# A change to a kernel

A Trainium2 kernel in Tile for eight cores. Each change is traced through the code before it is run; then its result is given, and at the end why.

## The inputs

From the reference program:

~~~python
kernel_name = 'mk_hybrid_d1_jaxref_r4_600c7b'
~~~

The reference program's inputs, by name, type and shape, before any split over the cores:

~~~text
L0_attn_a_x: bfloat16 [8, 512, 256]
L0_attn_a_wq: bfloat16 [256, 256]
L0_attn_a_wk: bfloat16 [256, 256]
L0_attn_a_wv: bfloat16 [256, 256]
L0_attn_a_wo: bfloat16 [256, 256]
L0_attn_a_w1: bfloat16 [256, 704]
L0_attn_a_w2: bfloat16 [704, 256]
L0_attn_a_w3: bfloat16 [256, 704]
L0_attn_a_ln1_g: bfloat16 [256]
L0_attn_a_ln1_b: bfloat16 [256]
L0_attn_a_ln2_g: bfloat16 [256]
L0_attn_a_ln2_b: bfloat16 [256]
L0_attn_b_w_q: bfloat16 [256, 256]
L0_attn_b_w_k: bfloat16 [256, 256]
L0_attn_b_w_v: bfloat16 [256, 256]
L0_attn_b_w_o: bfloat16 [256, 256]
L0_ffn_gate_w: bfloat16 [8, 256]
L0_ffn_fc1_w: bfloat16 [8, 1024, 256]
L0_ffn_fc1_b: bfloat16 [8, 1, 1024]
L0_ffn_fc2_w: bfloat16 [8, 1024, 256]
L0_ffn_fc2_b: bfloat16 [8, 1, 256]
~~~

## The kernel

This version passes the check below. Lines that stand in the diff are not repeated here, as marked.

~~~python
import numpy as np
import ml_dtypes
import concourse.bass as bass
import concourse.tile as tile
from concourse import mybir
from concourse.kernels.custom_comms.mesh import tile_mesh_allgather_device
F32 = mybir.dt.float32
# ... lines 8 to 13 stand in the diff
EPS = 1e-5
NEG = -1e30
CORES = [list(range(8))]
def input_shard_spec():
    cores = ("core_a", "core_b", "hbm")
    return {"L0_attn_a_x": (cores, None, None), "L0_ffn_fc1_w": (cores, None, None)}
def _tables():
    hd = 16
    freqs = 1.0 / 10000.0 ** (np.arange(0, hd, 2, dtype=np.float32) / hd)
    ang = np.outer(np.arange(512, dtype=np.float32), freqs)
    c, s = np.cos(ang).T, np.sin(ang).T
    rope = np.zeros((128, 512), np.float32)
    for h in range(4):
        for i in range(8):
            rope[32 * h + 2 * i] = c[i]
            rope[32 * h + 2 * i + 1] = c[i]
            rope[32 * h + 16 + 2 * i] = -s[i]
            rope[32 * h + 16 + 2 * i + 1] = s[i]
    i = np.arange(128)[:, None]
    j = np.arange(128)[None, :]
    ninf = np.float32(NEG)
    prev = np.where(j >= i, 0.0, ninf)
    cur = np.where(j <= i, 0.0, ninf)
    allm = np.full((128, 128), ninf)
    mq0 = np.concatenate([allm, cur, prev, cur], 1)
    mq1 = np.concatenate([prev, cur, prev, cur], 1)
    mk = np.concatenate([cur.T, prev.T, cur.T, prev.T], 1)
    masks = np.concatenate([mq0, mq1, mk], 1).astype(ml_dtypes.bfloat16)
    dm = np.zeros((128, 128), np.float32)
    for h in range(4):
        for r in range(16):
            dm[32 * h + r, 32 * h + r] = 1
            dm[32 * h + 16 + r, 32 * h + r] = 1
    ident = np.eye(128, dtype=np.float32)
    triu = np.triu(np.ones((128, 128), np.float32), 1)
    bfc = np.concatenate([ident, dm, triu, np.ones((128, 128))], 1).astype(ml_dtypes.bfloat16)
    onesrow = np.zeros((128, 1), np.float32)
    onesrow[16::32] = 64.0
    before = (np.arange(8)[None, :] < np.arange(8)[:, None]).astype(np.float32)
    return rope, masks, bfc, np.concatenate([ident, onesrow], 1), before
def kernel(tc, ins, outs):
    nc = tc.nc
    PE, V, A, G = nc.tensor, nc.vector, nc.scalar, nc.gpsimd
    rope_np, masks_np, bfc_np, fc_np, before_np = _tables()
    rope_d = nc.inline_tensor(rope_np, name="t_rope")
    masks_d = nc.inline_tensor(masks_np, name="t_masks")
    bfc_d = nc.inline_tensor(bfc_np, name="t_bfc")
    fc_d = nc.inline_tensor(fc_np, name="t_fc")
    before_d = nc.inline_tensor(before_np, name="t_before")
    pid = nc.sync.partition_id()
    with (
        tc.sbuf_pool(name="const", bufs=1) as cp,
        tc.sbuf_pool(name="work", bufs=1) as wp,
        tc.psum_pool(name="psS", bufs=3) as ps_s,
        tc.psum_pool(name="psO", bufs=1) as ps_o,
    ):
        def ct(shape, dt, name):
            return cp.tile(shape, dt, name=name)
        def pss():
            return ps_s.tile([128, 2, 512], F32, name="pss")
        turn = [0]
        def pso(which=None):
            if which is None:
                turn[0] ^= 1
                which = turn[0]
            return ps_o.tile([128, 512], F32, name=f"pso{which}")
        x_sb = ct([128, 4, 256], BF, "x_sb")
        nc.sync.dma_start(out=x_sb[:], in_=ins["L0_attn_a_x"][0].rearrange("(t p) d -> p t d", p=128))
        bfc = ct([128, 4, 128], BF, "bfc")
        nc.scalar.dma_start(out=bfc[:], in_=bfc_d[:, :].rearrange("p (a b) -> p a b", a=4))
        ident, dmat, triu, ones = bfc[:, 0, :], bfc[:, 1, :], bfc[:, 2, :], bfc[:, 3, :]
        fc = ct([128, 129], F32, "fc")
        nc.scalar.dma_start(out=fc[:], in_=fc_d[:, :])
        ident_f, onesrow = fc[:, 0:128], fc[:, 128:129]
        stage = ct([128, 128], BF, "stage")
        V.memset(stage[:], 0.0)
        rows = {}
        at = 0
        nc.scalar.dma_start(out=stage[0:64, :], in_=ins["L0_ffn_fc1_b"][:, 0, :].rearrange("e (t p) -> (e t) p", p=128))
        nc.scalar.dma_start(out=stage[64:80, :], in_=ins["L0_ffn_gate_w"][:, :].rearrange("e (t p) -> (e t) p", p=128))
        for n, nm in enumerate(("ln1_g", "ln1_b", "ln2_g", "ln2_b")):
            nc.scalar.dma_start(out=stage[80 + 2 * n:82 + 2 * n, :],
                                in_=ins["L0_attn_a_" + nm][:].rearrange("(t p) -> t p", p=128))
        def load_kd(name, src, cols):
            t = ct([128, 2, cols], BF, name)
            nc.sync.dma_start(out=t[:], in_=src[:, :].rearrange("(k p) c -> p k c", p=128))
            return t
# ... lines 101 to 107 stand in the diff
        bkn = early[:, 1, :].rearrange("p (g c) -> p g c", g=4)
        nc.scalar.dma_start(out=fc1n, in_=ins["L0_ffn_fc1_w"][0].rearrange("(t p) d -> p t d", p=128))
        rope = ct([128, 512], F32, "rope")
        nc.sync.dma_start(out=rope[:], in_=rope_d[:, :])
        masks = ct([128, 3, 512], BF, "masks")
        nc.sync.dma_start(out=masks[:], in_=masks_d[:, :].rearrange("p (a b) -> p a b", a=3))
        wo = load_kd("wo", ins["L0_attn_a_wo"], 256)
        w1 = load_kd("w1", ins["L0_attn_a_w1"], 704)
        w3 = load_kd("w3", ins["L0_attn_a_w3"], 704)
        w2 = ct([128, 6, 256], BF, "w2")
        nc.sync.dma_start(out=w2[:, 0:5, :], in_=ins["L0_attn_a_w2"][0:640, :].rearrange("(t p) c -> p t c", p=128))
        nc.sync.dma_start(out=w2[0:64, 5, :], in_=ins["L0_attn_a_w2"][640:704, :])
        fc2 = [ct([128, 8, 256], BF, f"fc2_{e}") for e in range(8)]
        for e in range(8):
            nc.sync.dma_start(out=fc2[e][:], in_=ins["L0_ffn_fc2_w"][e].rearrange("(t p) d -> p t d", p=128))
        b2 = ct([8, 256], BF, "b2")
        nc.sync.dma_start(out=b2[:], in_=ins["L0_ffn_fc2_b"][:, 0, :])
        V.memset(bqn, 0.0)
        V.memset(bkn, 0.0)
        for h in range(4):
            for t_, nm in ((bqn, "w_q"), (bkn, "w_k")):
                src = ins["L0_attn_b_" + nm][:, :].rearrange("(g h r) c -> h r g c", h=4, r=16)
                nc.sync.dma_start(out=t_[32 * h:32 * h + 16, :, :], in_=src[h])
        bvn = load_kd("bvn", ins["L0_attn_b_w_v"], 256)
        bon = load_kd("bon", ins["L0_attn_b_w_o"], 256)
        before = ct([128, 8], F32, "before")
        nc.sync.dma_start(out=before[:], in_=before_d[bass.ds(pid, 1), :].to_broadcast([128, 8]))
        ident_h = ct([128, 128], HF, "ident_h")
        V.tensor_copy(ident_h[:], ident)
        ident_h = ident_h[:]
        ident_m = ct([128, 128], BF, "ident_m")
        V.tensor_scalar(ident_m[:], ident, 1.0 / 64.0, None, OP.mult)
        ident_m = ident_m[:]
        neghalf = ct([128, 4], F32, "neghalf")
        V.memset(neghalf[:], -0.5)
        pt = pss()
        ptb = pt[:].rearrange("p a b -> p (a b)").bitcast(BF)
# ... lines 145 to 151 stand in the diff
            done = 0
            while done < n:
                m = min(16, n - done)
                p = pss()
                pb = p[:].rearrange("p a b -> p (a b)").bitcast(BF)
                for i in range(m):
                    PE.transpose(pb[:, i * 128:(i + 1) * 128], blocks[done + i], ident)
                evac(dst[:, done * 128:(done + m) * 128], pb[:, 0:m * 128])
                done += m
        def acopy(o, i):
            A.copy(o, i)
        def vcopy(o, i):
            V.tensor_copy(o, i)
        def ln_stats(src, nm):
            st = wp.tile([128, 4, 6], F32, name="st_" + nm)
            mv = wp.tile([128, 4, 2], F32, name="mv_" + nm)
            for t in range(4):
                V.bn_stats(st[:, t, :], src[:, t, :])
                V.bn_aggr(mv[:, t, :], st[:, t, :])
            return mv
        def rsqrt_eps(v, nm):
            ve = wp.tile([128, 4], F32, name="ve_" + nm)
            V.tensor_scalar(ve[:], v, EPS, None, OP.add)
            r = wp.tile([128, 4], F32, name="r_" + nm)
            G.tensor_tensor(r[:], ve[:], neghalf[:], OP.pow)
            return r
        def normed(dst, src, mv, r):
            for t in range(4):
                V.tensor_scalar(dst[:, t, :], src[:, t, :], mv[:, t, 0:1], r[:, t:t + 1], OP.subtract, OP.mult)
        def to_T(src, evac2):
            for k in range(2):
                p = pso()
                pb = p[:].bitcast(HF)
                for t in range(4):
                    PE.transpose(pb[:, t * 128:(t + 1) * 128], src[:, t, k * 128:(k + 1) * 128], ident_h)
                evac2(k, pb[:, 0:512])
        zer = ct([128, 272], BF, "zer")
        G.memset(zer[:], 0.0)
        negms = [ct([128, 4, 4, 32], BF, f"negm{i}") for i in range(2)]
        for t_ in negms:
            G.memset(t_[:], 0.0)
# ... lines 193 to 199 stand in the diff
            def max_unit(c, g, hp, u):
                negm = negms[c % 2]
                p = pss()
                if window:
                    for hh in range(2):
                        PE.matmul(p[:, hh, :], ident, masks[:, u, :], start=True, stop=True)
                    for tt in range(2):
                        t = 2 * u + tt
                        for hh in range(2):
                            r0 = 32 * (2 * hp + hh)
                            lo = max(0, t - 1)
                            w = (t + 1 - lo) * 128
                            PE.matmul(p[:, hh, tt * 256 + 256 - w:tt * 256 + 256],
                                      q[r0:r0 + 32, g, t * 128:(t + 1) * 128],
                                      k[r0:r0 + 32, g, lo * 128:(t + 1) * 128],
                                      start=False, stop=True, skip_group_check=True)
                    V.tensor_reduce(negm[:, 2 * u:2 * u + 2, 2 * hp:2 * hp + 2, 16].rearrange("p t h -> p h t"),
                                    p[:].rearrange("p h (t c) -> p h t c", t=2), AX.X, OP.max, negate=True)
                else:
                    for hh in range(2):
                        r0 = 32 * (2 * hp + hh)
                        PE.matmul(p[:, hh, :], q[r0:r0 + 32, g, u * 128:(u + 1) * 128], k[r0:r0 + 32, g, :],
                                  start=True, stop=True)
                    V.tensor_reduce(negm[:, u, 2 * hp:2 * hp + 2, 16], p[:], AX.X, OP.max, negate=True)
            def max_close(c, g, hps):
                negm = negms[c % 2]
# ... lines 226 to 235 stand in the diff
                width = 384 if (window and u == 1) else 512
                if window:
                    for hh in range(2):
                        PE.matmul(p[:, hh, 0:width], ident, masks[:, 2, 0:width], start=True, stop=True)
                    for tt in range(2):
                        s = 2 * u + tt
                        w = min(2, 4 - s) * 128
                        for hh in range(2):
                            r0 = 32 * (2 * hp + hh)
                            PE.matmul(p[:, hh, tt * 256:tt * 256 + w], k[r0:r0 + 32, g, s * 128:(s + 1) * 128],
                                      qa[r0:r0 + 32, g, s * 128:s * 128 + w],
                                      start=False, stop=True, skip_group_check=True)
                else:
                    for hh in range(2):
                        r0 = 32 * (2 * hp + hh)
                        PE.matmul(p[:, hh, :], k[r0:r0 + 32, g, u * 128:(u + 1) * 128], qa[r0:r0 + 32, g, :],
                                  start=True, stop=True)
                A.activation(pr[:, :, 0:width], p[:, :, 0:width], ACT.Exp, scale=0.25)
                pending.append(lambda: pv_unit(g, hp, u, pr))
            def pv_unit(g, hp, u, pr):
                if g not in pos:
                    po = pso(1)
                    pos[g] = po[:, 0:272].rearrange("p (t h c) -> p t h c", t=4, h=4)
                    PE.matmul(po[:, 0:272], ident, zer[:], start=True, stop=True)
                pov = pos[g]
                for hh in range(2):
                    h = 2 * hp + hh
                    if window:
                        jobs = [(t, s, (s % 2) * 256 + (t - s) * 128)
                                for s in (2 * u, 2 * u + 1) for t in (s, s + 1) if t < 4]
                    else:
                        jobs = [(t, u, t * 128) for t in range(4)]
                    for t, s, off in jobs:
                        PE.matmul(pov[:, t, h, :], pr[:, hh, off:off + 128], vaug[:, s, 4 * g + h, :],
                                  start=False, stop=True, skip_group_check=True)
                if hp == 1 and u == (1 if window else 3):
                    rec = wp.tile([128, 4, 4, 1], F32, name="rec", bufs=2)
                    V.reciprocal(rec[:], pov[:, :, :, 16:17])
                    V.tensor_tensor(osb[:, :, 64 * g:64 * g + 64].rearrange("p t (h c) -> p t h c", h=4),
                                    pov[:, :, :, 0:16], rec[:].to_broadcast([128, 4, 4, 16]), OP.mult)
            eq = []
            close = None
            for c in range(len(chunks) + 1):
                mq = []
                if c < len(chunks):
                    g, hps = chunks[c]
                    mq = [(c, g, hp, u) for hp in hps for u in range(2 if window else 4)]
                n = 0
                while mq or eq or close:
# ... lines 285 to 297 stand in the diff
                        pending.pop(0)()
                    if not mq and c < len(chunks) and not close:
                        break
                if c < len(chunks):
                    close = (c,) + chunks[c]
            for f in fills:
                f()
            while pending:
                pending.pop(0)()
            return osb
        def project_out(osb, wo_, nm):
            oT = wp.tile([128, 2, 512], HF, name="oT_")
            to_T(osb, lambda k, pb: A.copy(oT[:, k, :], pb))
            p = pss()
            pv = p[:].rearrange("p a (b c) -> p (a b) c", b=2)
            for t in range(4):
                for k in range(2):
                    PE.matmul(pv[:, t, :], oT[:, k, t * 128:(t + 1) * 128], wo_[:, k, :], start=(k == 0), stop=(k == 1))
            return pv
        def vproj(xT, w, nm):
            vaug = wp.tile([128, 4, 16, 17], HF, name="vaug_")
            G.memset(vaug[:, :, :, 16:17], 1.0)
            p = pss()
            pv = p[:].rearrange("p a (b c) -> p (a b) c", b=2)
            for t in range(4):
                for k in range(2):
                    PE.matmul(pv[:, t, :], xT[:, k, t * 128:(t + 1) * 128], w[:, k, :], start=(k == 0), stop=(k == 1))
            for t in range(4):
                A.copy(vaug[:, t, :, 0:16], pv[:, t, :].rearrange("p (h c) -> p h c", h=16))
            return vaug
        transposes(fc1t, [fc1n[:, i // 2, (i % 2) * 128:(i % 2) * 128 + 128] for i in range(16)], acopy)
        fc1a = ct([128, 8, 2048], BF, "fc1a")
        tile_mesh_allgather_device(tc, fc1a[:], fc1t, "R p f -> S p R f", replica_groups=CORES)
        fc1 = [fc1a[:, e, :].rearrange("p (a b) -> p a b", a=16) for e in range(8)]
        def pad_w(src, nm):
            t = ct([128, 2, 16, 32], BF, nm)
            for k in range(2):
                s = src[:, k, :].rearrange("p (h c) -> p h c", h=16)
                G.tensor_copy(t[:, k, :, 0:16], s)
                s2 = src[:, k, :].rearrange("p (h i two) -> p h i two", h=16, two=2)
                d2 = t[:, k, :, 16:32].rearrange("p h (i two) -> p h i two", two=2)
                G.tensor_copy(d2[:, :, :, 0], s2[:, :, :, 1])
                G.tensor_copy(d2[:, :, :, 1], s2[:, :, :, 0])
            return t
        wqp = pad_w(wq, "wqp")
        wkp = pad_w(wk, "wkp")
        mv = ln_stats(x_sb, "a")
        var = mv[:, :, 1]
        r1 = rsqrt_eps(var, "a1")
        v2 = wp.tile([128, 4], F32, name="v2")
        V.tensor_tensor(v2[:], r1[:], r1[:], OP.mult)
        V.tensor_tensor(v2[:], v2[:], var, OP.mult)
        r2 = rsqrt_eps(v2[:], "a2")
        V.tensor_tensor(r2[:], r2[:], r1[:], OP.mult)
        ln0 = ct([128, 4, 256], F32, "ln0")
        normed(ln0, x_sb, mv, r1)
        xa = wp.tile([128, 4, 256], HF, name="xa")
        normed(xa, x_sb, mv, r2)
        xaT = wp.tile([128, 2, 512], HF, name="xaT")
        to_T(xa, lambda k, pb: V.tensor_scalar(xaT[:, k, :], pb, svec[:, 80 + k:81 + k], svec[:, 82 + k:83 + k],
                                               OP.mult, OP.add))
        qa_ = wp.tile([128, 4, 512], HF, name="q_a")
        ka_ = wp.tile([128, 4, 512], HF, name="k_a")
        rtmp = {}
        def raw(g):
            p = pss()
            for i, w in enumerate((wqp, wkp)):
                for k in range(2):
                    PE.matmul(p[:, i, :], w[:, k, 4 * g:4 * g + 4, :].rearrange("p a b -> p (a b)"), xaT[:, k, :],
                              start=(k == 0), stop=(k == 1))
            rtmp[g] = wp.tile([128, 2, 512], HF, name="rtmp", bufs=2)
            V.tensor_tensor(rtmp[g][:], p[:], rope[:].unsqueeze(1).to_broadcast([128, 2, 512]), OP.mult)
        def rot(g):
            p = pss()
            for i in range(2):
                PE.matmul(p[:, i, :], dmat, rtmp[g][:, i, :], start=True, stop=True)
            A.copy(qa_[:, g, :], p[:, 0, :])
            A.activation(ka_[:, g, :], p[:, 1, :], ACT.Identity, bias=onesrow)
        raw(0)
        raw(1)
        rot(0)
        va = vproj(xaT, wv, "a")
        rot(1)
        osb = attention("a", qa_, ka_, va, True,
                        [lambda: raw(2), lambda: rot(2), lambda: raw(3), lambda: rot(3)])
# ... lines 383 to 388 stand in the diff
        normed(xf, hres, mv, r)
        xfT = wp.tile([128, 2, 512], HF, name="xaT")
# ... lines 391 to 397 stand in the diff
            p = pss()
# ... lines 399 to 409 stand in the diff
            for ht in range(6):
                m = 128 if ht < 5 else 64
                PE.matmul(pv[:, t, :], hg[0:m, ht, t * 128:(t + 1) * 128], w2[0:m, ht, :], start=(ht == 0), stop=(ht == 5))
# ... lines 413 to 535 stand in the diff
        r = rsqrt_eps(mv[:, :, 1], "b")
        xb = wp.tile([128, 4, 256], HF, name="xa")
        normed(xb, x2, mv, r)
        xbT = wp.tile([128, 2, 512], HF, name="xaT")
        to_T(xb, lambda k, pb: V.tensor_copy(xbT[:, k, :], pb))
        qb_ = wp.tile([128, 4, 512], HF, name="q_a")
        kb_ = wp.tile([128, 4, 512], HF, name="k_a")
        def qk_b(g):
            p = pss()
            for i, w in enumerate((bqT, bkT)):
                for k in range(2):
                    PE.matmul(p[:, i, :], w[:, k, g, :], xbT[:, k, :], start=(k == 0), stop=(k == 1))
            A.copy(qb_[:, g, :], p[:, 0, :])
            A.activation(kb_[:, g, :], p[:, 1, :], ACT.Identity, bias=onesrow)
        qk_b(0)
        vb = vproj(xbT, bvT[:].rearrange("p a b c -> p a (b c)"), "b")
        osb = attention("b", qb_, kb_, vb, False, [lambda: qk_b(1), lambda: qk_b(2), lambda: qk_b(3)])
# ... lines 553 to 564 stand in the diff
~~~

## The check

Each version is built for the chip and then run in the instruction-level simulator with its race detector on. The run must end, and the outputs must be finite and agree with the reference within bounds. A version can fail by a data race, a semaphore race, a deadlock, NaN or inf, wrong values, a read of memory that it has not written, or a refusal by the build. The simulator fills memory that was never written with NaN and refuses most reads of bytes that still belong to an earlier tile. Tile gives a tile its slot at its first write; tiles of one tag take their slots in the order in which the code first writes them, while other ready work may be reordered; a deadlock over slots is found when the kernel is built.

## Change 1, to the kernel above

~~~diff
--- before.py
+++ after.py
@@ -8,6 +8,7 @@
 BF = mybir.dt.bfloat16
 HF = mybir.dt.float16
 U32 = mybir.dt.uint32
+I32 = mybir.dt.int32
 ACT = mybir.ActivationFunctionType
 OP = mybir.AluOpType
 AX = mybir.AxisListType
@@ -101,7 +102,8 @@
         wq = load_kd("wq", ins["L0_attn_a_wq"], 256)
         wk = load_kd("wk", ins["L0_attn_a_wk"], 256)
         wv = load_kd("wv", ins["L0_attn_a_wv"], 256)
-        early = wp.tile([128, 8, 1024], BF, name="every")
+        early = wp.tile([128, 2, 8, 512], BF, name="every")
+        early = early[:].rearrange("p a b c -> p (a b c)").rearrange("p (a b) -> p a b", a=8)
         fc1n = early[:, 2:4, :].rearrange("p a (t d) -> p (a t) d", t=4)
         fc1t = early[:, 4:6, :].rearrange("p a b -> p (a b)")
         bqn = early[:, 0, :].rearrange("p (g c) -> p g c", g=4)
@@ -145,7 +147,7 @@
         PE.transpose(ptb[:, 0:128], stage[:], ident)
         svec = ct([128, 128], F32, "svec")
         V.tensor_copy(svec[:], ptb[:, 0:128])
-        gateT = ct([128, 2, 8], F32, "gateT")
+        gateT = ct([128, 2, 8], BF, "gateT")
         V.tensor_copy(gateT[:], svec[:, 64:80].rearrange("p (e k) -> p k e", k=2))
         def transposes(dst, blocks, evac):
             n = len(blocks)
@@ -193,7 +195,7 @@
         def attention(nm, q, k, vaug, window, fills):
             osb = wp.tile([128, 4, 256], HF, name="osb_")
             qa = wp.tile([128, 4, 512], HF, name="qa_")
-            chunks = [(0, [0]), (0, [1]), (1, [0, 1]), (2, [0, 1]), (3, [0]), (3, [1])]
+            chunks = [(g, [hp]) for g in range(4) for hp in range(2)]
             fills = list(fills)
             pos = {}
             pending = []
@@ -226,10 +228,12 @@
                 h0, nh = 2 * hps[0], 2 * len(hps)
                 r0, r1 = 32 * h0, 32 * (h0 + nh)
                 pn = pso(0)
+                PE.matmul(pn[r0:r1, :], ident_h[:, r0:r1], q[:, g, :], start=True, stop=True)
                 for t in range(4):
                     PE.matmul(pn[r0:r1, t * 128:(t + 1) * 128],
-                              negm[:, t, h0:h0 + nh, :].rearrange("p a b -> p (a b)"), ident_m, start=True, stop=True)
-                V.tensor_tensor(qa[r0:r1, g, :], q[r0:r1, g, :], pn[r0:r1, :], OP.add)
+                              negm[:, t, h0:h0 + nh, :].rearrange("p a b -> p (a b)"), ident_m,
+                              start=False, stop=True, skip_group_check=True)
+                A.copy(qa[r0:r1, g, :], pn[r0:r1, :])
             def exp_unit(g, hp, u):
                 p = pss()
                 pr = wp.tile([128, 2, 512], HF, name="prob", bufs=6)
@@ -285,13 +289,15 @@
                     if mq:
                         max_unit(*mq.pop(0))
                         n += 1
+                    late = []
                     if close and (n >= 1 or not mq):
                         max_close(*close)
                         cc, cg, chps = close
-                        eq += [(cg, hp, u) for hp in chps for u in range(2 if window else 4)]
+                        late = [(cg, hp, u) for hp in chps for u in range(2 if window else 4)]
                         close = None
-                    elif eq:
+                    if eq:
                         exp_unit(*eq.pop(0))
+                    eq += late
                     if fills:
                         fills.pop(0)()
                     while len(pending) > 2:
@@ -383,6 +389,13 @@
         pw = project_out(osb, wo, "a")
         hres = ct([128, 4, 256], F32, "hres")
         V.tensor_tensor(hres[:], pw, ln0[:], OP.add)
+        bqT = ct([128, 2, 4, 128], BF, "bqT")
+        bkT = ct([128, 2, 4, 128], BF, "bkT")
+        bvT = ct([128, 2, 2, 128], BF, "bvT")
+        boT = ct([128, 2, 2, 128], BF, "boT")
+        for t_, n_, ng in ((bqT, bqn, 4), (bkT, bkn, 4), (bvT, bvn, 2), (boT, bon, 2)):
+            transposes(t_[:].rearrange("p a b c -> p (a b c)"),
+                       [n_[:, g, k * 128:(k + 1) * 128] for k in range(2) for g in range(ng)], acopy)
         mv = ln_stats(hres, "f")
         r = rsqrt_eps(mv[:, :, 1], "f")
         xf = wp.tile([128, 4, 256], HF, name="xa")
@@ -391,7 +404,7 @@
         to_T(xf, lambda k, pb: V.tensor_scalar(xfT[:, k, :], pb, svec[:, 84 + k:85 + k], svec[:, 86 + k:87 + k],
                                                OP.mult, OP.add))
         xres = ct([128, 4, 256], F32, "xres")
-        V.tensor_tensor(xres[:], hres[:], x_sb[:], OP.add)
+        G.tensor_tensor(xres[:], hres[:], x_sb[:], OP.add)
         hg = wp.tile([128, 6, 512], BF, name="H", bufs=2)
         for ht in range(6):
             m = 128 if ht < 5 else 64
@@ -399,11 +412,13 @@
             for i, w in enumerate((w1, w3)):
                 for k in range(2):
                     PE.matmul(p[0:m, i, :], w[:, k, ht * 128:ht * 128 + m], xfT[:, k, :], start=(k == 0), stop=(k == 1))
-            th = wp.tile([128, 512], F32, name="th")
+            th = wp.tile([128, 512], F32, name="th", bufs=2)
             A.activation(th[0:m, :], p[0:m, 0, :], ACT.Tanh, scale=0.5)
-            u = wp.tile([128, 512], F32, name="u")
+            up = wp.tile([128, 512], BF, name="up", bufs=2)
+            A.copy(up[0:m, :], p[0:m, 1, :])
+            u = wp.tile([128, 512], BF, name="u", bufs=2)
             V.scalar_tensor_tensor(u[0:m, :], th[0:m, :], 1.0, p[0:m, 0, :], OP.add, OP.mult)
-            V.tensor_tensor(hg[0:m, ht, :], u[0:m, :], p[0:m, 1, :], OP.mult)
+            V.tensor_tensor(hg[0:m, ht, :], u[0:m, :], up[0:m, :], OP.mult)
         p = pss()
         pv = p[:].rearrange("p a (b c) -> p (a b) c", b=2)
         for t in range(4):
@@ -413,123 +428,226 @@
         x1 = ct([128, 4, 256], F32, "ln0")
         V.scalar_tensor_tensor(x1[:].rearrange("p a b -> p (a b)"), pv.rearrange("p a b -> p (a b)"), 0.5,
                                xres[:].rearrange("p a b -> p (a b)"), OP.mult, OP.add)
-        bqT = ct([128, 2, 4, 128], BF, "bqT")
-        bkT = ct([128, 2, 4, 128], BF, "bkT")
-        bvT = ct([128, 2, 2, 128], BF, "bvT")
-        boT = ct([128, 2, 2, 128], BF, "boT")
-        for t_, n_, ng in ((bqT, bqn, 4), (bkT, bkn, 4), (bvT, bvn, 2), (boT, bon, 2)):
-            transposes(t_[:].rearrange("p a b c -> p (a b c)"),
-                       [n_[:, g, k * 128:(k + 1) * 128] for k in range(2) for g in range(ng)], vcopy)
-        def moe(xin, nm):
+        lt8 = ct([128, 8, 8], F32, "lt8")
+        G.memset(lt8[:], 1.0)
+        G.affine_select(out=lt8[:], in_=lt8[:], pattern=[[1, 8], [-1, 8]], compare_op=OP.is_gt, fill=0.0, base=0,
+                        channel_multiplier=0)
+        iota = ct([128, 1024], HF, "iota")
+        G.iota(iota[:], [[1, 1024]], base=0, channel_multiplier=0, allow_small_or_imprecise_dtypes=True)
+        iota8 = ct([128, 4, 8], F32, "iota8")
+        G.iota(iota8[:], [[0, 4], [1, 8]], base=0, channel_multiplier=0, allow_small_or_imprecise_dtypes=True)
+        rhs2 = ct([128, 2, 4, 2], HF, "rhs2")
+        G.iota(rhs2[:, :, :, 0], [[0, 2], [128, 4]], base=0, channel_multiplier=1, allow_small_or_imprecise_dtypes=True)
+        engs = (mybir.EngineType.PE, mybir.EngineType.Activation, mybir.EngineType.DVE)
+        shape = {eng: [eng.shape_register(i) for i in range(8)] for eng in (PE, A, V)}
+        def moe(xin, nm, done=None):
             mv = ln_stats(xin, "m" + nm)
             r = rsqrt_eps(mv[:, :, 1], "m" + nm)
             xn = wp.tile([128, 4, 256], F32, name="xn")
+            hi = wp.tile([128, 4, 256], HF, name="xa")
+            lo = wp.tile([128, 4, 256], HF, name="osb_")
             normed(xn, xin, mv, r)
-            xT32 = wp.tile([128, 2, 512], F32, name="xT32")
+            for t in range(4):
+                A.copy(hi[:, t, :], xn[:, t, :])
+            for t in range(4):
+                V.tensor_tensor(lo[:, t, :], xn[:, t, :], hi[:, t, :], OP.subtract)
             xT = wp.tile([128, 2, 512], HF, name="xaT")
-            for k in range(2):
-                p = pso()
-                for t in range(4):
-                    PE.transpose(p[:, t * 128:(t + 1) * 128], xn[:, t, k * 128:(k + 1) * 128], ident_f)
-                A.copy(xT32[:, k, :], p[:])
-                V.tensor_copy(xT[:, k, :], p[:])
+            to_T(hi, lambda k, pb: A.copy(xT[:, k, :], pb))
+            xlo = wp.tile([128, 2, 512], HF, name="oT_")
+            to_T(lo, lambda k, pb: V.tensor_copy(xlo[:, k, :], pb))
             pl = pso()
             for t in range(4):
-                for k in range(2):
-                    PE.matmul(pl[:, t * 8:t * 8 + 8], xT32[:, k, t * 128:(t + 1) * 128], gateT[:, k, :],
-                              start=(k == 0), stop=(k == 1))
+                for i, src in enumerate((xT, xlo)):
+                    for k in range(2):
+                        PE.matmul(pl[:, t * 8:t * 8 + 8], src[:, k, t * 128:(t + 1) * 128], gateT[:, k, :],
+                                  start=(i + k == 0), stop=(i + k == 2))
             lg = wp.tile([128, 4, 8], F32, name="lg")
             V.tensor_copy(lg[:], pl[:, 0:32].rearrange("p (t e) -> p t e", t=4))
             mx = wp.tile([128, 4, 8], F32, name="mx")
             ix = wp.tile([128, 4, 8], U32, name="ix")
             for t in range(4):
                 V.max(mx[:, t, :], lg[:, t, :])
+            for t in range(4):
                 V.max_index(ix[:, t, :], mx[:, t, :], lg[:, t, :])
             ixf = wp.tile([128, 4, 8], F32, name="ixf")
             V.tensor_copy(ixf[:], ix[:])
-            iota8 = wp.tile([128, 4, 8], F32, name="iota8")
-            G.iota(iota8[:], [[0, 4], [1, 8]], base=0, channel_multiplier=0, allow_small_or_imprecise_dtypes=True)
             mk = wp.tile([128, 2, 4, 8], F32, name="mk")
             mkb = wp.tile([128, 2, 4, 8], BF, name="mkb")
             for j in range(2):
-                V.tensor_tensor(mk[:, j, :, :], iota8[:], ixf[:, :, j:j + 1].to_broadcast([128, 4, 8]), OP.is_equal)
-            V.tensor_copy(mkb[:], mk[:])
-            dlt = wp.tile([128, 4], F32, name="dlt")
-            V.tensor_tensor(dlt[:], mx[:, :, 1], mx[:, :, 0], OP.subtract)
-            gt = wp.tile([128, 2, 4], F32, name="gt")
-            A.activation(dlt[:], dlt[:], ACT.Exp)
-            V.tensor_scalar(gt[:, 0, :], dlt[:], 1.0, None, OP.add)
-            V.reciprocal(gt[:, 0, :], gt[:, 0, :])
-            V.tensor_tensor(gt[:, 1, :], dlt[:], gt[:, 0, :], OP.mult)
+                V.tensor_tensor(mkb[:, j, :, :], iota8[:], ixf[:, :, j:j + 1].to_broadcast([128, 4, 8]), OP.is_equal)
+            A.copy(mk[:], mkb[:])
+            pcnt = pso()
+            for t in range(4):
+                PE.matmul(pcnt[:, 0:16], ones, mkb[:, :, t, :], start=(t == 0), stop=(t == 3))
             pc = pso()
             pcv = pc[:, 0:64].rearrange("p (j t e) -> p j t e", j=2, t=4)
             PE.matmul(pc[:, 0:64], triu, mkb[:].rearrange("p j t e -> p (j t e)"), start=True, stop=True)
             for s in range(1, 4):
                 PE.matmul(pcv[:, :, s:4, :], ones, mkb[:, :, 0:4 - s, :], start=False, stop=True, skip_group_check=True)
-            pcnt = pso()
-            for t in range(4):
-                PE.matmul(pcnt[:, 0:16], ones, mkb[:, :, t, :], start=(t == 0), stop=(t == 3))
-            cnt = wp.tile([128, 16], F32, name="cnt" + nm)
-            V.tensor_copy(cnt[:], pcnt[:, 0:16])
+            cnt = wp.tile([128, 2, 8], F32, name="cnt" + nm)
+            V.tensor_copy(cnt[:].rearrange("p j e -> p (j e)"), pcnt[:, 0:16])
             allc = wp.tile([128, 8, 16], F32, name="allc" + nm)
-            tile_mesh_allgather_device(tc, allc[:], cnt[:], "R p f -> S p R f", replica_groups=CORES)
+            tile_mesh_allgather_device(tc, allc[:], cnt[:].rearrange("p j e -> p (j e)"), "R p f -> S p R f",
+                                       replica_groups=CORES)
             loc = wp.tile([128, 2, 4, 8], F32, name="loc")
-            V.tensor_copy(loc[:], pcv)
-            tmpc = wp.tile([128, 16, 8], F32, name="tmpc")
-            V.tensor_tensor(tmpc[:], allc[:].rearrange("p r f -> p f r"),
-                            before[:].unsqueeze(1).to_broadcast([128, 16, 8]), OP.mult)
-            offs = wp.tile([128, 2, 8], F32, name="offs")
-            V.tensor_reduce(offs[:].rearrange("p a b -> p (a b)"), tmpc[:], AX.X, OP.add)
+            A.copy(loc[:], pcv)
             tot = wp.tile([128, 8], F32, name="tot")
-            V.tensor_reduce(tot[:], allc[:, :, 0:8].rearrange("p r f -> p f r"), AX.X, OP.add)
-            V.tensor_tensor(offs[:, 1, :], offs[:, 1, :], tot[:], OP.add)
+            V.tensor_tensor(tot[:], cnt[:, 0, :], cnt[:, 1, :], OP.add)
+            ltot = wp.tile([128, 8, 8], F32, name="ltot")
+            V.tensor_tensor(ltot[:], lt8[:], tot[:].unsqueeze(1).to_broadcast([128, 8, 8]), OP.mult)
+            base = wp.tile([128, 2, 8], F32, name="base")
+            V.tensor_reduce(base[:, 0, :], ltot[:], AX.X, OP.add)
+            V.tensor_tensor(base[:, 1, :], base[:, 0, :], cnt[:, 0, :], OP.add)
+            ci = wp.tile([1, 16], I32, name="ci" + nm)
+            V.tensor_scalar(ci[0:1, 0:8], tot[0:1, :], 1.0, None, OP.max)
+            V.tensor_copy(ci[0:1, 8:16], base[0:1, 0, :])
+            sl = wp.tile([128, 2, 4, 8], F32, name="sl")
             for j in range(2):
-                V.tensor_tensor(loc[:, j, :, :], loc[:, j, :, :],
-                                offs[:, j, :].unsqueeze(1).to_broadcast([128, 4, 8]), OP.add)
-            V.scalar_tensor_tensor(loc[:].rearrange("p a b c -> p (a b c)"), loc[:].rearrange("p a b c -> p (a b c)"),
-                                   1024.0, mk[:].rearrange("p a b c -> p (a b c)"), OP.is_lt, OP.mult)
-            for j in range(2):
-                V.tensor_tensor(loc[:, j, :, :], loc[:, j, :, :],
-                                gt[:, j, :].unsqueeze(2).to_broadcast([128, 4, 8]), OP.mult)
+                V.tensor_tensor(sl[:, j, :, :], loc[:, j, :, :],
+                                base[:, j, :].unsqueeze(1).to_broadcast([128, 4, 8]), OP.add)
+            V.tensor_tensor(sl[:], sl[:], mk[:], OP.mult)
+            slot = wp.tile([128, 2, 4, 1], F32, name="slot")
+            V.tensor_reduce(slot[:, :, :, 0], sl[:], AX.X, OP.add)
+            _, vals = nc.values_load_multi_w_load_instructions(
+                ci[0:1, 0:16], engines=engs, min_val=0, max_val=1024,
+                skip_runtime_bounds_check_because="counts of 512 tokens with two experts each, clamped from below")
+            for eng in (PE, A, V):
+                for i in range(0, 8, 4):
+                    eng.move_shape([shape[eng][e] for e in range(i, i + 4)], [[(1, vals[e])] for e in range(i, i + 4)])
+            big = wp.tile([128, 2, 8, 512], BF, name="every")
+            bigf = big[:].rearrange("p a b c -> p (a b c)")
+            xc = bigf[:, 0:3072].rearrange("p (k s) -> p k s", k=2)
+            yc = bigf[:, 3072:6144].rearrange("p (k s) -> p k s", k=2)
+            ys = bigf[:, 6144:8192].rearrange("p (s d) -> p s d", s=8)
+            G.memset(xc[:, :, 1024:1536], 0.0)
+            hot = [wp.tile([128, 2, 1024], HF, name=n) for n in ("q_a", "k_a", "qa_", "xn")]
+            px = [pss(), pss()]
+            for t in range(4):
+                for j in range(2):
+                    V.tensor_scalar(hot[t][:, j, :], iota[:], slot[:, j, t, :], None, OP.is_equal)
+                srcs = [hot[t][:, 0, :], hot[t][:, 1, :]]
+                if t >= 2:
+                    both = wp.tile([128, 1024], HF, name="prob", bufs=6)
+                    V.tensor_tensor(both[:], srcs[0], srcs[1], OP.add)
+                    srcs = [both[:]]
+                for k in range(2):
+                    for i, sc_ in enumerate(srcs):
+                        for h in range(2):
+                            PE.matmul(px[k][:, h, :], hi[:, t, k * 128:(k + 1) * 128], sc_[:, h * 512:(h + 1) * 512],
+                                      start=(t == 0 and i == 0), stop=(t == 3))
+            for k in range(2):
+                A.copy(xc[:, k, 0:512], px[k][:, 0, :])
+                V.tensor_copy(xc[:, k, 512:1024], px[k][:, 1, :])
             ge = wp.tile([128, 4, 8], F32, name="ge")
-            V.tensor_tensor(ge[:], loc[:, 0, :, :], loc[:, 1, :, :], OP.add)
-            geb = wp.tile([128, 4, 8], BF, name="geb")
-            V.tensor_copy(geb[:], ge[:])
             geT = wp.tile([8, 512], BF, name="geT")
-            pg = pso()
-            pgb = pg[:].bitcast(BF)
-            for t in range(4):
-                PE.transpose(pgb[0:8, t * 128:(t + 1) * 128], geb[:, t, :], ident)
-            V.tensor_copy(geT[:], pgb[0:8, 0:512])
-            acc = ct([128, 4, 256], F32, "hres" if nm == "1" else "ln0")
-            p = pss()
-            pv = p[:].rearrange("p a (b c) -> p (a b) c", b=2)
-            for t in range(4):
-                PE.matmul(pv[:, t, :], geT[:, t * 128:(t + 1) * 128], b2[:], start=True, stop=True)
-            V.tensor_tensor(acc[:], pv, xin[:], OP.add)
-            for e in range(8):
+            gm = [wp.tile([128, 2, 512], HF, name=n, bufs=2) for n in ("rtmp", "rtmp", "th", "th")]
+            sc = wp.tile([128, 8, 2], F32, name="sc")
+            def gates():
+                gt = wp.tile([128, 2, 4], F32, name="gt")
+                dlt = wp.tile([128, 4], F32, name="dlt")
+                V.tensor_tensor(dlt[:], mx[:, :, 1], mx[:, :, 0], OP.subtract)
+                A.activation(dlt[:], dlt[:], ACT.Exp)
+                V.tensor_scalar(gt[:, 0, :], dlt[:], 1.0, None, OP.add)
+                V.reciprocal(gt[:, 0, :], gt[:, 0, :])
+                V.tensor_tensor(gt[:, 1, :], dlt[:], gt[:, 0, :], OP.mult)
+                tmpc = wp.tile([128, 16, 8], F32, name="tmpc")
+                V.tensor_tensor(tmpc[:], allc[:].rearrange("p r f -> p f r"),
+                                before[:].unsqueeze(1).to_broadcast([128, 16, 8]), OP.mult)
+                offs = wp.tile([128, 2, 8], F32, name="offs")
+                V.tensor_reduce(offs[:].rearrange("p a b -> p (a b)"), tmpc[:], AX.X, OP.add)
+                V.tensor_reduce(tot[:], allc[:, :, 0:8].rearrange("p r f -> p f r"), AX.X, OP.add)
+                V.tensor_tensor(offs[:, 1, :], offs[:, 1, :], tot[:], OP.add)
+                for j in range(2):
+                    V.tensor_tensor(loc[:, j, :, :], loc[:, j, :, :],
+                                    offs[:, j, :].unsqueeze(1).to_broadcast([128, 4, 8]), OP.add)
+                V.scalar_tensor_tensor(loc[:].rearrange("p a b c -> p (a b c)"), loc[:].rearrange("p a b c -> p (a b c)"),
+                                       1024.0, mk[:].rearrange("p a b c -> p (a b c)"), OP.is_lt, OP.mult)
+                for j in range(2):
+                    V.tensor_tensor(loc[:, j, :, :], loc[:, j, :, :],
+                                    gt[:, j, :].unsqueeze(2).to_broadcast([128, 4, 8]), OP.mult)
+                gv = wp.tile([128, 2, 4], F32, name="gv")
+                V.tensor_reduce(gv[:], loc[:], AX.X, OP.add)
+                V.tensor_copy(rhs2[:, :, :, 1], gv[:])
+                geb = wp.tile([128, 4, 8], BF, name="geb")
+                V.tensor_tensor(geb[:], loc[:, 0, :, :], loc[:, 1, :, :], OP.add)
+                pg = pss()
+                pgb = pg[:].rearrange("p a b -> p (a b)").bitcast(BF)
+                for t in range(4):
+                    PE.transpose(pgb[0:8, t * 128:(t + 1) * 128], geb[:, t, :], ident)
+                V.tensor_copy(geT[:], pgb[0:8, 0:512])
+                pi = pss()
+                for s in range(8):
+                    for t in range(4):
+                        for j in range(2):
+                            PE.matmul(pi[:, 0, 2 * s:2 * s + 2], hot[t][:, j, s * 128:(s + 1) * 128], rhs2[:, j, t, :],
+                                      start=(t + j == 0), stop=(t == 3 and j == 1))
+                V.tensor_copy(sc[:].rearrange("p s c -> p (s c)"), pi[:, 0, 0:16])
+            def gate_rows(s):
+                V.tensor_scalar(gm[s // 2][:, s % 2, :], iota[:, 0:512], sc[:, s, 0:1], sc[:, s, 1:2], OP.is_equal, OP.mult)
+            def fetch(e):
+                xe = wp.tile([128, 2, 512], BF, name="prob", bufs=6)
+                V.tensor_copy(xe[:], xc[:, :, bass.ds(vals[8 + e], 512)])
+                return xe
+            def up(e, xe):
+                sp, sa, sv = shape[PE][e], shape[A][e], shape[V][e]
                 H = wp.tile([128, 8, 512], BF, name="H", bufs=2)
                 for hp in range(4):
                     p = pss()
                     for i in range(2):
-                        ht = 2 * hp + i
                         for k in range(2):
-                            PE.matmul(p[:, i, :], fc1[e][:, 2 * ht + k, :], xT[:, k, :], start=(k == 0), stop=(k == 1))
+                            PE.matmul(p[:, i, :].shape_from_register(sp), fc1[e][:, 2 * (2 * hp + i) + k, :],
+                                      xe[:, k, :].shape_from_register(sp), start=(k == 0), stop=(k == 1))
                     for i in range(2):
                         ht = 2 * hp + i
                         bias = svec[:, e * 8 + ht:e * 8 + ht + 1]
-                        if ht % 8 < 5:
-                            A.activation(H[:, ht, :], p[:, i, :], ACT.Relu, bias=bias)
+                        if ht in (0, 2, 4, 6, 7):
+                            A.activation(H[:, ht, :].shape_from_register(sa), p[:, i, :].shape_from_register(sa),
+                                         ACT.Relu, bias=bias)
                         else:
-                            V.tensor_scalar(H[:, ht, :], p[:, i, :], bias, 0.0, OP.add, OP.max)
-                p = pss()
-                pv = p[:].rearrange("p a (b c) -> p (a b) c", b=2)
-                for t in range(4):
+                            V.tensor_scalar(H[:, ht, :].shape_from_register(sv), p[:, i, :].shape_from_register(sv),
+                                            bias, 0.0, OP.add, OP.max)
+                return H
+            def down(e, H):
+                sp = shape[PE][e]
+                for k in range(2):
+                    py = pso()
                     for ht in range(8):
-                        PE.matmul(pv[:, t, :], H[:, ht, t * 128:(t + 1) * 128], fc2[e][:, ht, :],
-                                  start=(ht == 0), stop=(ht == 7))
-                for t in range(4):
-                    V.scalar_tensor_tensor(acc[:, t, :], pv[:, t, :], ge[:, t, e:e + 1], acc[:, t, :], OP.mult, OP.add)
+                        PE.matmul(py[:].shape_from_register(sp), fc2[e][:, ht, k * 128:(k + 1) * 128],
+                                  H[:, ht, :].shape_from_register(sp), start=(ht == 0), stop=(ht == 7))
+                    (A.copy if k else V.tensor_copy)(yc[:, k, bass.ds(vals[8 + e], 512)], py[:])
+            xes = {0: fetch(0), 1: fetch(1)}
+            hs = {0: up(0, xes[0])}
+            for e in range(8):
+                if e + 2 < 8:
+                    xes[e + 2] = fetch(e + 2)
+                if e + 1 < 8:
+                    hs[e + 1] = up(e + 1, xes[e + 1])
+                if e == 1:
+                    gates()
+                if 3 <= e < 7:
+                    gate_rows(2 * e - 6)
+                    gate_rows(2 * e - 5)
+                down(e, hs[e])
+            pt = pss()
+            ptb = pt[:].rearrange("p a b -> p (a b)").bitcast(BF)
+            for h in range(2):
+                for s in range(4 * h, 4 * h + 4):
+                    for k in range(2):
+                        PE.transpose(ptb[:, s * 256 + k * 128:s * 256 + k * 128 + 128], yc[:, k, s * 128:(s + 1) * 128],
+                                     ident)
+                (A.copy if h else V.tensor_copy)(ys[:, 4 * h:4 * h + 4, :].rearrange("p s d -> p (s d)"),
+                                                 ptb[:, h * 1024:(h + 1) * 1024])
+            acc = ct([128, 4, 256], F32, "hres" if nm == "1" else "ln0")
+            for t2 in range(2):
+                po = pso()
+                for t in (2 * t2, 2 * t2 + 1):
+                    o = po[:, (t % 2) * 256:(t % 2) * 256 + 256]
+                    PE.matmul(o, geT[:, t * 128:(t + 1) * 128], b2[:], start=True, stop=False)
+                    for s in range(8):
+                        PE.matmul(o, gm[s // 2][:, s % 2, t * 128:(t + 1) * 128], ys[:, s, :], start=False, stop=(s == 7))
+                    V.tensor_tensor(acc[:, t, :], o, xin[:, t, :], OP.add)
+                if done:
+                    done(t2, acc)
             return acc
         x2 = moe(x1, "1")
         mv = ln_stats(x2, "b")
@@ -553,12 +671,14 @@
         pw = project_out(osb, boT[:].rearrange("p a b c -> p a (b c)"), "b")
         x3 = ct([128, 4, 256], F32, "xres")
         V.tensor_tensor(x3[:], pw, x2[:], OP.add)
-        x4 = moe(x3, "2")
-        mine = wp.tile([128, 4, 256], BF, name="xa")
-        V.tensor_copy(mine[:], x4[:])
-        every = wp.tile([128, 8, 1024], BF, name="every")
-        tile_mesh_allgather_device(tc, every[:], mine[:].rearrange("p t d -> p (t d)"), "R p f -> S p R f",
-                                   replica_groups=CORES)
-        for rr in range(8):
-            nc.sync.dma_start(out=outs[0][rr].rearrange("(t p) d -> p t d", p=128),
-                              in_=every[:, rr, :].rearrange("p (t d) -> p t d", t=4))
+        def send(half, acc):
+            mine = wp.tile([128, 512], BF, name="u", bufs=2)
+            every = wp.tile([128, 8, 512], BF, name="H", bufs=2)
+            V.tensor_copy(mine[:], acc[:, 2 * half:2 * half + 2, :].rearrange("p t d -> p (t d)"))
+            tile_mesh_allgather_device(tc, every[:], mine[:], "R p f -> S p R f", replica_groups=CORES)
+            for rr in range(8):
+                eng = nc.sync if rr % 2 else nc.scalar
+                eng.dma_start(
+                    out=outs[0][rr, half * 256:half * 256 + 256, :].rearrange("(t p) d -> p t d", p=128),
+                    in_=every[:, rr, :].rearrange("p (t d) -> p t d", t=2))
+        moe(x3, "2", send)
~~~

### Trace

1. The hunks in order.
   - `I32` is added.
   - `early` becomes `[128, 2, 8, 512]`, tag "every", flattened to the old view.
   - `gateT` becomes BF.
   - `chunks` becomes eight (g, hp) pairs.
   - `max_close` adds q on PE into `pn`, and `A.copy` fills `qa`.
   - The exp queue gains `late`.
   - The `bqT`..`boT` transposes move ahead of the FFN.
   - `xres` goes to G. `th`, `up` and `u` get two slots.
   - `moe` is rewritten: hi/lo logits, local slots, one-hot gather into `xc`, shape registers, `down` into `yc`, scatter through `gm`.
   - The output is sent in halves through `send`, tags "u" and "H".

2. `early`: 2*8*512 = 8192 elements, the same as 8*1024. `early[:, 2:4, :]` and `early[:, 4:6, :]` index the same elements as before. The later tile "every" (`big`) is first written after the `bqn`/`bkn` transposes, which now stand before `moe`. The slot order is sound.

3. `max_close`: does the negm add meet set bits? For hp=1, r0:r1 = 64:128. `PE.matmul(pn[r0:r1, :], ident_h[:, r0:r1], q[:, g, :], start=True...)` writes all 512 columns in those two quadrants. The four `start=False` matmuls then add, which agrees with the Trainium skill's PSUM page on has_written bits. `q[:, g, :]` has all 128 rows written by `A.copy(qa_[:, g, :]...)`, so zero weights meet finite values. Closed.

4. The queue. At c=0 with window, mq has two units and close is None. At c=1, n becomes 1, `max_close` of chunk 0 runs, eq is empty, then eq receives two units. At c=8, mq is empty, close runs, and the older eq drains before `late`. `exp_unit` therefore always follows its `max_close`. The fills put raw(2), rot(2) in c=0 and raw(3), rot(3) in c=1, ahead of g=2 at c=4. For "b", qk_b(1) runs in c=0 and is needed at c=2. Closed.

5. Logits: start only at i+k=0 and stop only at i+k=2, so four matmuls add up per t. `hi` and `lo` are HF, and `gateT` holds values that came from BF input. Each t opens a group only after the previous one is complete, so clearing the bank's bits loses no data.

6. Slots: does every token pair get one place? `lt8` keeps i-j>0, so `base[:,0,e]` is the sum of `tot` over smaller e; j=1 starts after `cnt[:,0,e]`. All 1024 pairs fill 0..1023 exactly. `iota` in HF is exact up to 1023. The bounds for `bass.ds(vals[8 + e], 512)`: at most 1024+512 = 1536, the width of `xc` and `yc`. Columns 1024:1536 of `xc` are zeroed and 0:1024 come from `px`, so `fetch` reads written bytes.

7. `px`: for each k and h, the first matmul is t=0, i=0, in its own bank, and the last is t=3. Tiles `hot` reuse "q_a", "k_a", "qa_", "xn" at 4 KiB each, whose earlier tiles are finished. "prob" takes two `both` tiles, then eight `xe`, each consumed by `up`. "H": `up(e+1)` needs the slot of H e-1, already read by `down(e-1)`. No cycle over slots appears.

8. `up`: the matmuls write the first n columns of `p[:, i, :]`, n being the count held in the register, clamped to at least 1. Relu on A and V reads n columns and writes n columns of H. `down` reads n columns of H. The pieces agree, a token choosing an expert at most once, so n ≤ 512.

9. `down`: `PE.matmul(py[:].shape_from_register(sp), ...)` writes n columns of `py`. The next line is `(A.copy if k else V.tensor_copy)(yc[:, k, bass.ds(vals[8 + e], 512)], py[:])`, which reads all 512. Who wrote columns n..511 of this `py`? It is a fresh `pso()` tile; no memset and no other matmul targets it. Eight experts share 1024 pairs, so n averages 128, and about 384 columns are read without a write under this tile.

10. Could the leftovers be valid, earlier bytes? For pso0, `pn` filled 512 columns, but those belong to an earlier tile. For pso1, earlier writers are `to_T` (512 HF, 256 words), `po[:, 0:272]`, `pl` 0:32, and `pcnt`/`pc` up to 64. Columns 272..511 of pso1 have no writer before the first `down`, unless an expert takes more than 272 tokens. They would be the NaN fill. One of k=0 and k=1 lands on pso1 for every expert, since `down` calls `pso()` twice.

11. Does it reach the output? Expert e+1 starts at base[e]+tot[e], so its copy overwrites the tail of expert e. After e=7 the tail lies at 1024 and beyond, and the transposes read only columns 0..1023. The WAW order holds, since Tile orders the overlapping copies of each k as the code writes them, in expert order. The final values would be right; the read itself remains what the check refuses. On a tracker that took the matmul as covering the whole tile and let NaN pass, nothing would show.

12. Remaining places.
   - `pi` groups are complete before each next start.
   - `gate_rows` at e=3..6 covers rows 0..7, after `gates()` at e=1.
   - `ptb` columns reach 7*256+255 = 2047, the tile's width.
   - In `acc`, the second t starts its group after the first has stopped, and V has the sum intact.
   - `send` uses "H" after H has been read, and its gather ordering rests on left-out library lines.
   - How shape registers are tracked is not printed, and the Trainium skill does not say.

13. Weighing: routing, slots, masks and accumulation come out right on paper. The one access without cover is the full-width copy of `py` in step 9, met at the first `down` in moe "1" on every schedule, whenever n < 512. Under the stated check it is expected to fail as a read of unwritten or earlier-tile PSUM bytes. The doubt is whether that read is caught, since the values are overwritten before use.

Verdict before the run: it reads memory that it has not written, or goes out of bounds (chance of passing: 36 in 100).

### Result

The version read memory that it had not written, or went out of bounds.

~~~text
concourse.bass_interp.WorkerFailure: Worker process crashed during simulation: 1 (exit code 1), 2 (exit code 1), 3 (exit code 1), 4 (exit code 1), 5 (exit code 1), 6 (exit code 1), 7 (exit code 1), 8 (exit code 1)
Worker 1 raised RuntimeError: Attempt to read data for psum tensor pso0_1310 (id: 91) accessed memory that's potentially conflicting with
- pso0_684 (line 80, id: 49)
- pso0_731 (line 80, id: 53)
- pso0_1059 (line 80, 
~~~

## Trying a fix

Step 9 found it. The message's `pso0_1310` is likely the `py` of `down`; bytes past its register-held width still belong to `pso0_684`, `pso0_731` and `pso0_1059`, where the message is cut. Every byte that the 512-wide copy reads needs a write in this `py`; a memset supplies that.

~~~diff
--- before.py
+++ after.py
@@ -612,4 +612,5 @@
                 for k in range(2):
                     py = pso()
+                    V.memset(py[:], 0.0)
                     for ht in range(8):
                         PE.matmul(py[:].shape_from_register(sp), fc2[e][:, ht, k * 128:(k + 1) * 128],
~~~

The memset claims all 512 fp32 columns, then the first matmul has `start=True` and overwrites its n columns, so sums stay right. The zero tail in `yc` is overwritten by later experts or lies past column 1023. No new space is needed, and Tile orders memset, matmuls and copy. The risk is a second fault hidden behind this read, in the register-sized accesses or in the two half gathers. Chance of passing: 76 in 100.

The patched version passed the check.

The patched version passed, but was not run on a chip; the run bears out that the bytes past the register-held width lacked a write in this `py`. The memset gives that read written bytes, at the price of 16 vector instructions in each `moe` and a wait of each tile's first matmul on V. It only quiets the check: by the code, the copied tail is overwritten or never read with or without it, so the outputs are the same. Bounding the copy by `shape[A][e]` and `shape[V][e]` is another place to mend, untested. That the two half gathers are sound rested on library lines left out.

## Why change 1 failed

The deciding rule is that the simulator refuses most reads of bytes that still belong to an earlier tile, this copy's among them, even where the values are overwritten before use. It comes from the stated check. Before the change, each evacuating copy read only columns that matmuls of fixed width had written in that same tile.

By the code a chip would not be harmed: expert e+1 starts at base plus count and overwrites the tail, Tile keeps the overlapping copies of each k in expert order, and after the last expert the tail starts at column 1024, which the transposes do not read.

On a chip. Not run.

The trace in hindsight. The forecast was right, and step 9 decided it. The result settles step 13's doubt, "whether that read is caught": it is.

Step 10 is false in one detail: it lists `pcnt` among the writers of pso1. In the first `moe`, the `pso()` calls run hi k=0, k=1, lo k=0, k=1, `pl`, `pcnt`, `pc`, `py`, and they alternate starting with pso1, so `pcnt` is on pso0, and so is the first `py`. Its conclusion stands: the printed code writes no column of pso1 past 271 before the first `down`, since `to_T`'s `pb[:, 0:512]` fills 256 words and the `pss` tiles come from the other PSUM pool. On pso0, `pn` had filled 512 columns.

Steps 6, 8 and 11 hold: the pairs fill slots 0..1023, `up` and the matmuls of `down` agree in width, and the tails are overwritten or lie past what is read. Step 12 left the gathers and the tracking of shape registers open.

To carry over. When a change bounds a matmul's output by a shape register, compare its columns with those the evacuating copy reads, and look for a write of the extra columns in that same tile, even where the copied values are overwritten later.
